# A change to a kernel

A Trainium2 kernel in raw Bass. Each change is traced through the code before it is run; then its result is given, and at the end why.

## The inputs

From the reference program:

~~~python
kernel_name = 'mk_recurrent_d1_jaxref_r8_d548a4'
~~~

The reference program's inputs, by name, type and shape:

~~~text
L0_attn_X: float32 [4, 1024, 128]
L0_attn_Wq: float32 [128, 1024]
L0_attn_Wk: float32 [128, 1024]
L0_attn_Wv: float32 [128, 1024]
L0_attn_Wpost: float32 [1024, 128]
L0_ffn_weight: float32 [128, 128]
L0_ffn_bias: float32 [128]
~~~

## The kernel

This version passes the check below. Parts that the changes do not touch are left out, as marked.

~~~python
from contextlib import ExitStack
import concourse.bass as bass
from concourse import mybir
def gated_attention_kernel(nc, x, wq, wk, wv, wpost, ffn_w, ffn_b, ident_in, neg_eye_in, out):
    F32, F32R = mybir.dt.float32, mybir.dt.float32r
    ALU, ACT, AX = mybir.AluOpType, mybir.ActivationFunctionType, mybir.AxisListType
    P = 128
    B, S, D = x.shape
    HD = wq.shape[1]
    DH = 64
    HP = HD // (2 * DH)
    NP = B * HP
    NT = B * S // P
    KT = S // P
    HALF = 512
    NS = 2 * NP
    QT = HALF // P
    NB = S // P
    QBK = 4
    SQ = 32
    LN_EPS, Q_EPS, Q_MAX, QB = 1e-5, 1e-30, 7.5, 32
    max_d = nc.dram_tensor("max_scratch", (2 * (HALF // P), P // SQ, SQ), F32, kind="Internal").ap()
    sum_d = nc.dram_tensor("sum_scratch", (2, P // SQ, SQ, HALF // SQ), F32, kind="Internal").ap()
    inv_d = nc.dram_tensor("inv_scratch", (2, HALF), F32, kind="Internal").ap()
    att_d = nc.dram_tensor("att_scratch", (NP, P, S), F32, kind="Internal").ap()
    x_t = x.rearrange("b (t p) d -> p (b t) d", p=P)
    out_t = out.rearrange("b (t p) d -> p (b t) d", p=P)
# ... lines 28 to 40 stand in the diff
                before.append(("turn_x", n - 1))
# ... lines 42 to 58 stand in the diff
        at = (s + 1, 2 * r + 4) if r < 2 else (s + 2, 2 * r - 4)
        return [(at[0], at[1] + i) for i in (0, 1)] if at[0] < NS else []
# ... lines 61 to 66 stand in the diff
    fill_number = {use: i for i, use in enumerate(u for u in FILLS if u[0] != "quant")}
    BY_VECTOR = ((0, 2, 4, 6), (0,))
    def by_vector(s, j):
        return 0 < s < NS - 1 and j in BY_VECTOR[s % 2]
    def order(s):
        return [j ^ 1 if by_vector(s, j - j % 2) else j for j in range(KT)]
    def exps_until(s, j):
        return KT * s + order(s).index(j) + 1
    def subtractions_until(s, j):
        done = sum(by_vector(e, i) for e in range(s) for i in range(KT))
        return done + sum(by_vector(s, i) for i in range(j + 1))
    own = [slice(0, DH), slice(DH, P)]
    halves = (slice(0, HALF), slice(HALF, S))
    with ExitStack() as ctx:
        sb = lambda n, s, d=F32: ctx.enter_context(nc.sbuf_tensor(n, s, d))
        sem = lambda n: ctx.enter_context(nc.semaphore(n))
        w_v = sb("w_v", [P, HD])
        xT = sb("xTs", [P, S])
        with ExitStack() as rounded:
            sbr = lambda n, s: rounded.enter_context(nc.sbuf_tensor(n, s, F32R))
            q_hi, q_lo = ([sbr(f"{n}{z}", [P, S]) for z in (0, 1)] for n in ("q_hi", "q_lo"))
            k_hi, k_lo = ([sbr(f"{n}{z}", [P, S]) for z in (0, 1)] for n in ("k_hi", "k_lo"))
            max_rows = [sbr(f"max_rows{z}", [P, HALF]) for z in (0, 1)]
            xT_hi, xT_lo = sbr("xT_hi", [P, S]), sbr("xT_lo", [P, S])
            wq_hi, wq_lo, wk_hi, wk_lo = (sbr(f"w{n}", [P, HD]) for n in ("q_hi", "q_lo", "k_hi", "k_lo"))
        q_hi_back, q_lo_back, k_hi_back = ([sb(f"{n}_back{z}", [P, S]) for z in (0, 1)] for n in ("q_hi", "q_lo", "k_hi"))
# ... lines 93 to 96 left out
        ones_r, minus_r = sb("ones_r", [P, P], F32R), sb("minus_r", [P, P], F32R)
# ... lines 98 to 100 left out
        with ExitStack() as early:
            first_rows = early.enter_context(nc.sbuf_tensor("first_rows", [P, HALF], F32R))
        raw = [sb(f"raw{z}", [P, HALF]) for z in (1, 0)][::-1]
        max_rep = [sb(f"max_rep{z}", [P, 2, HALF]) for z in (0, 1)]
        group_sums, sums = sb("group_sums", [P, 2 * HALF // SQ]), sb("sums", [P, P // SQ, 2 * HALF // P])
# ... lines 106 to 108 left out
        w_q, w_k = att[HP - 2], att[HP - 1]
        half_maxes = sb("half_maxes", [P, 2, QT, 2])
        ident = sb("ident2", [P, P])
        neg_eye = sb("neg_eye", [P, QT])
# ... lines 113 to 127 left out
        back = [flat(x_in), xT[:, :]] + [split_back[k][:, :] for k in range(6)]
# ... lines 129 to 135 left out
        TC = HALF // P
        NC = NT // TC
        scores = [ctx.enter_context(nc.psum_tensor(f"scores{u}", [P, 2, HALF], F32)) for u in (0, 1)]
        acc = ctx.enter_context(nc.psum_tensor("acc", [P, HALF], F32))
        peaks = ctx.enter_context(nc.psum_tensor("peaks", [P, 2, HALF], F32))
        extra = ctx.enter_context(nc.psum_tensor("extra", [P, HALF], F32))
        x_loaded, ident_loaded, consts_loaded = sem("x_loaded"), sem("ident_loaded"), sem("consts_loaded")
        ffn_w_loaded = sem("ffn_w_loaded")
        w0_loaded, w_loaded = sem("w0_loaded"), sem("w_loaded")
        x0_loaded = [sem(f"x0_loaded{k}") for k in (0, 1)]
        summed, means_ready, squared, centred = sem("summed"), sem("means_ready"), sem("squared"), sem("centred")
        var_summed, var_ready, root_ready = sem("var_summed"), sem("var_ready"), sem("root_ready")
        inverse_ready, refined, xn_ready = sem("inverse_ready"), sem("refined"), sem("xn_ready")
        block_maxima, block_scales, block_inverses = sem("block_maxima"), sem("block_scales"), sem("block_inverses")
        xT_ready = sem("xT_ready")
        blocks_step, unscaled, quant_step, w_quantised = sem("blocks_step"), sem("unscaled"), sem("quant_step"), sem("w_quantised")
        att_loaded = [sem(f"att_loaded{k}") for k in range(NP - HP)]
        x_loaded_back = [sem(f"x_loaded_back{c}") for c in range(NC)]
        wp_loaded, gated, gelu_done = sem("wp_loaded"), sem("gated"), sem("gelu_done")
        post_done, post_read, res_step, result_done, written = (sem(k) for k in ("post_done", "post_read", "res_step", "result_done", "written"))
        consts_set = sem("consts_set")
        first_filled = sem("first_filled")
        extra_filled, extra_read = sem("extra_filled"), sem("extra_read")
        peaks_filled, peaks_read = sem("peaks_filled"), sem("peaks_read")
        maxima_ready, maxima_turned = sem("maxima_ready"), sem("maxima_turned")
        max_stored, max_loaded, rep_loaded = sem("max_stored"), sem("max_loaded"), sem("rep_loaded")
        subtracted = sem("subtracted")
        group_summed = sem("group_summed")
        sums_stored, sums_loaded = sem("sums_stored"), sem("sums_loaded")
        combined, flat_inverted = sem("combined"), sem("flat_inverted")
        inv_stored, inv_loaded = sem("inv_stored"), sem("inv_loaded")
        highs_ready, lows_ready = sem("highs_ready"), sem("lows_ready")
        x_rounded, w_rounded, first_split = sem("x_rounded"), sem("w_rounded"), sem("first_split")
        x_split = sem("x_split")
        scores_ready, probs_ready, probs_summed = sem("scores_ready"), sem("probs_ready"), sem("probs_summed")
        pv_done, acc_read = sem("pv_done"), sem("acc_read")
        normalised = sem("normalised")
        stored = [sem(f"stored{k}") for k in range(HP)]
        block = ctx.enter_context(nc.Block())
        N_SET = 8
        N_WARM = 18
        first = {("x", 0, 0): scores[0][:, 0, :], ("q", 0, 0): acc[:, :], ("k", 0, 0): extra[:, :],
                 ("x", 0, 1): scores[0][:, 1, :], ("q", 0, 1): scores[1][:, 0, :], ("k", 0, 1): scores[1][:, 1, :]}
        FIRST = list(first)
        FIRST_PEAKS = (0, 2, 4, 6, 1, 3, 5, 7)
        parts = [(0, 0, NB // 2), (0, NB // 2, NB // 2)] + [(b, 0, NB) for b in range(1, B)]
        def part_of(b, k):
            return k if b == 0 else b + 1
        def high_number(use):
            name, n, half = use
            return 4 * n + 1 + ([("q", 0), ("k", 0), ("q", 1), ("k", 1)] if n == 0 else [("q", 0), ("k", 0), ("k", 1), ("q", 1)]).index((name, half))
        def above(eng, s, value):
            if value > 0:
                eng.wait_ge(s, value)
        def is_filled(eng, use):
            if use in first:
                eng.wait_ge(first_filled, FIRST.index(use) + 1)
            else:
                eng.wait_ge(extra_filled, fill_number[use] + 1)
        def bank(use):
            return first.get(use, extra[:, :])
        def is_read(eng, use):
            eng.wait_ge(extra_read, number[use] + 1)
        @block.sync
        def _(sp):
# ... lines 201 to 205 left out
            for w, src in ((w_q, wq), (w_k, wk), (w_v, wv)):
                sp.dma_start(w[:, 0:P], src[:, 0:P]).then_inc(w0_loaded, 16)
            sp.dma_start(ffn_in, ffn_w).then_inc(ffn_w_loaded, 16)
            sp.dma_start(ident[:, :], ident_in).then_inc(ident_loaded, 16)
            for w, src in ((w_q, wq), (w_k, wk), (w_v, wv)):
# ... lines 211 to 224 left out
            def store_maxima(s):
# ... lines 226 to 228 left out
                for g in range(P // SQ):
                    sp.dma_start(max_d[:, g, :], turned[g * SQ:g * SQ + 2 * QT, :]).then_inc(max_stored, 16)
            def load_maxima(s):
                sp.wait_ge(max_stored, 16 * (P // SQ) * s)
                above(sp, scores_ready, KT * (s - 1))
                for h in (0, 1):
                    sp.dma_start(max_rows[s % 2][h * DH:h * DH + 1, :].bitcast(F32),
                                 max_d[h * QT:(h + 1) * QT, :, :].rearrange("(a t) g q -> a (t g q)", a=1)).then_inc(max_loaded, 16)
# ... lines 237 to 245 left out
            def load_sums(s):
                sp.wait_ge(sums_stored, 16 * (s + 1))
                for h in (0, 1):
                    sp.dma_start(sums[own[h], :, :], sum_d[h].rearrange("g i b -> g (i b)").rearrange("g (r c) -> r g c", r=DH)).then_inc(sums_loaded, 16)
            def store_inverse(s):
                sp.wait_ge(flat_inverted, s + 1)
                above(sp, inv_loaded, 32 * s)
                sp.dma_start(inv_d.rearrange("h (r c) -> (h r) c", r=DH), sums_flat[:, :]).then_inc(inv_stored, 16)
            def spread_inverse(s):
                sp.wait_ge(inv_stored, 16 * (s + 1))
                above(sp, normalised, s - 1)
                for h in (0, 1):
                    sp.dma_start(inv[s % 2][own[h], :], inv_d[h:h + 1, :].broadcast_to([DH, HALF])).then_inc(inv_loaded, 16)
            load_next_x(1)
            for s in range(NS - 1):
# ... lines 261 to 272 left out
                for p in {NS - 8: (0,), NS - 3: (1, 2, 3), NS - 2: (4, 5, 6, 7)}.get(s, ()):
                    sp.wait_ge(stored[p], 32 * (B - 1))
                    sp.wait_ge(xn_ready, 2 * B)
# ... lines 276 to 320 left out
            sp.wait_ge(written, 16 * NC)
        @block.tensor
        def _(pe):
            mm = nc.tensor.matmul
            col = [(0, 0), (0, DH)]
            row = [(0, 0), (DH, 0)]
            def fill(use):
                if use in first:
                    return first[use], first_filled
                above(pe, extra_read, number[use])
                return extra[:, :], extra_filled
            def has_xT(b, half):
                if b == 0:
                    pe.wait_ge(xT_ready, half + 1)
# ... lines 335 to 359 stand in the diff
                w, filled = fill(use)
                pe.wait_ge(w_loaded if n > 0 else w0_loaded, 48)
                has_xT(n // HP, 1)
                for t in tiles:
                    for h in (0, 1):
                        tokens = half * HALF + t * P + h * DH
                        last = mm(w[own[h], t * P:(t + 1) * P], xT[:, tokens:tokens + DH], w_v[:, at:at + P],
                                  start=True, stop=True, tile_position=col[h])
                if tiles[-1] == QT - 1:
                    last.then_inc(filled, 1)
            def transpose_x(use):
                _, b, half = use
                w, filled = fill(use)
                pe.wait_ge(xn_ready, half + 1 if b == 0 else 2 * b + 2)
                for t in range(QT):
                    for h in (0, 1):
                        last = mm(w[own[h], t * P:(t + 1) * P], xn[b][:, half * QT + t, own[h]], ident[:, :],
                                  start=True, stop=True, tile_position=col[h])
                last.then_inc(filled, 1)
            def turn(use):
                w, filled = fill(use)
                pe.wait_ge(maxima_ready, use[1] + 1)
                for h in (0, 1):
                    last = mm(w[own[h], 0:P], maxes[:, h, :], ident[:, :], start=True, stop=True, tile_position=col[h])
                last.then_inc(filled, 1)
            def turn_square(use, src):
                w, filled = fill(use)
                if use[0] == "w":
                    pe.wait_ge(w_quantised, 1)
                else:
                    is_read(pe, ("quant", use[1]))
                for h in (0, 1):
                    last = mm(w[own[h], 0:P], src[:, own[h]], ident[:, :], start=True, stop=True, tile_position=col[h])
                last.then_inc(filled, 1)
            def ffn(use):
                w, filled = fill(use)
                is_read(pe, ("turn_x", use[1]))
                for h in (0, 1):
                    last = mm(w[own[h], 0:D], quant_T[:, own[h]], ffn_wT[:, :], start=True, stop=True, tile_position=col[h])
                last.then_inc(filled, 1)
            def run(use):
                kind = use[0]
                if kind in ("q", "k"):
                    project(use)
                elif kind == "v":
                    project_v(use)
                elif kind == "x":
                    transpose_x(use)
                elif kind == "turn":
                    turn(use)
                elif kind == "turn_x":
                    turn_square(use, quant[use[1] % 2][:, :])
                elif kind == "quant":
                    pass
                elif kind == "w":
                    turn_square(use, ffn_wq)
                else:
                    ffn(use)
            def peak(s, f):
                n, z = s // 2, (s // 2) % 2
                t, keys = (s % 2) * QT + f // 2, halves[f % 2]
                if f < 2 - s % 2:
                    pe.wait_ge(highs_ready, 4 * n + 2 + f + 2 * (s % 2))
                above(pe, peaks_read, 8 * s + f)
                for h in (0, 1):
# ... lines 425 to 432 stand in the diff
                    pe.wait_ge(lows_ready, 4)
                elif j == 0:
                    is_read(pe, ("kq"[s % 2], s // 2, 1))
                last_s, last_j = (s, j - 2) if j > 1 else (s - 1, KT - 2 + j)
                if last_s >= 0 and by_vector(last_s, last_j):
# ... lines 438 to 457 stand in the diff
                if k == 0:
                    above(pe, acc_read, s)
                    is_read(pe, ("v", s // 2, 1))
                pe.wait_ge(probs_ready, 8 * s + k + 1)
                for h in (0, 1):
                    last = mm(acc[own[h], :], vals[(s // 2) % 2][:, j, own[h]], probs[j][:, h, :],
                              start=(k == 0), stop=(k == KT - 1), tile_position=col[h])
                last.then_inc(pv_done, 1)
            def first_peak(i):
                f = FIRST_PEAKS[i]
                keys = halves[f % 2]
                pe.wait_ge(highs_ready, 2 if f % 2 == 0 else 4)
                above(pe, peaks_read, i - 1)
                for h in (0, 1):
                    last = mm((peaks if i % 2 == 0 else scores[0])[:, h, :], q_hi[0][own[h], f // 2 * P:(f // 2 + 1) * P],
                              k_hi[0][own[h], keys], start=True, stop=True, tile_position=row[h])
                last.then_inc(peaks_filled, 1)
            pe.wait_ge(consts_set, N_SET)
            for _ in range(N_WARM):
                mm(peaks[:, 0, :], ones_r[:, :], max_rows[0][:, :], start=True, stop=True)
# ... lines 478 to 487 left out
            project(("k", 0, 1))
            pe.wait_ge(lows_ready, 2)
            for i in range(3, 7):
                first_peak(i)
                project_v(("v", 0, 0), range(i - 3, i - 2))
            project_v(("v", 0, 1), range(0, 1))
            first_peak(7)
            project_v(("v", 0, 1), range(1, QT))
            turn(("turn", 0))
            for s in range(NS):
                for r in range(4):
                    before, behind = extras(s, r)
                    todo = fills(s, r)
# ... lines 501 to 507 stand in the diff
                        run(use)
                    if r > 0:
                        weigh(s, 2 * r - 2)
                        weigh(s, 2 * r - 1)
                    elif s > 0:
                        weigh(s - 1, 6)
                        weigh(s - 1, 7)
                    for at in todo[2:3]:
                        peak(*at)
                    for use in behind:
                        run(use)
                    for at in todo[3:]:
                        peak(*at)
            weigh(NS - 1, 6)
            weigh(NS - 1, 7)
            def post(p, half):
                b, h = p // HP, p % HP
                for t in range(TC):
                    for i in (0, 1):
                        tokens = half * HALF + t * P + i * DH
                        last = mm(scores[b % 2][own[i], half, t * D:(t + 1) * D], home[p][:, tokens:tokens + DH], wp[:, h, :],
                                  start=(h == 0 and t == 0), stop=(h == HP - 1 and t == TC - 1), tile_position=col[i])
                if h == HP - 1:
                    last.then_inc(post_done, 1)
# ... lines 532 to 537 left out
            for b in range(1, B):
                for half in (0, 1):
                    above(pe, post_read, 2 * b + half - 3)
# ... lines 541 to 544 left out
        def _(act):
# ... lines 546 to 550 left out
            def centre(b, part):
                act.wait_ge(means_ready, part_of(b, 0) + 1)
                for t in range(4 * part, 4 * part + 4):
                    last = sa.activation(x_in[:, t, :], x_in[:, t, :], ACT.Identity, bias=stats[:, 5, b, t:t + 1])
                if part == 1:
                    last.then_inc(centred, 1)
# ... lines 557 to 567 left out
            def scale_rows(b, part):
                act.wait_ge(refined, 4 * part_of(b, 0) + 4)
                for t in range(4 * part, 4 * part + 4):
                    last = sa.activation(xn[b][:, t, :], x_in[:, t, :], ACT.Copy, scale=stats[:, 3, b, t:t + 1])
                last.then_inc(xn_ready, 1)
            def unscale(t):
                act.wait_ge(block_inverses, t // NB + 1)
                act.wait_ge(extra_read, number["quant", t])
                for c in range(QBK):
                    last = sa.activation(extra[:, 2 * P + c * QB:2 * P + (c + 1) * QB], xn[t // NB][:, t % NB, c * QB:(c + 1) * QB],
                                         ACT.Copy, scale=blk_inv[:, t, c:c + 1])
                last.then_inc(unscaled, 1)
# ... lines 580 to 589 left out
            def copy_xT(use):
                _, b, half = use
                is_filled(act, use)
                sa.copy(xT[:, halves[half]], bank(use)).then_inc(xT_ready, 1)
            def copy_xT_later(use):
                _, b, half = use
                is_filled(act, use)
                sa.copy(xT[:, halves[half]], bank(use)).then_inc(extra_read, 1)
            def round_xT(use):
                _, b, half = use
                is_read(act, use)
                sa.copy(xT_hi[:, halves[half]], xT[:, halves[half]]).then_inc(x_rounded, 1)
            def high(use):
                name, n, half = use
                is_filled(act, use)
                dst = (q_hi if name == "q" else k_hi)[n % 2]
                sa.copy(dst[:, halves[half]], bank(use)).then_inc(highs_ready, 1)
            def copy_v(use):
                _, n, half = use
                is_filled(act, use)
                sa.copy(vals[n % 2][:, half * QT:(half + 1) * QT, :].rearrange("p t e -> p (t e)"), bank(use)).then_inc(extra_read, 1)
            def copy_square(use, dst):
                is_filled(act, use)
                sa.copy(dst[:, :], extra[:, 0:P]).then_inc(extra_read, 1)
            def copy_acc(s):
                act.wait_ge(pv_done, 8 * s + 8)
                above(act, normalised, s - 1)
                sa.copy(raw[s % 2][:, :], acc[:, :]).then_inc(acc_read, 1)
            def exps(s, k):
                j = order(s)[k]
                if by_vector(s, j):
                    act.wait_ge(subtracted, subtractions_until(s, j))
                    src = probs[j]
                else:
                    act.wait_ge(scores_ready, 8 * s + j + 1)
                    src = scores[j % 2]
                    if s > 0:
                        before = order(s - 1).index(j)
                        act.wait_ge(pv_done, 8 * (s - 1) + before + 1)
                        act.wait_ge(probs_summed, 7 * (s - 1) + max(1, before))
                sa.activation(probs[j][:, :, :], src[:, :, :], ACT.Exp, scale=DH ** -0.5).then_inc(probs_ready, 1)
# ... lines 631 to 637 left out
            for half in (0, 1):
                copy_xT(("x", 0, half))
                for name in "qk":
                    high((name, 0, half))
            act.wait_ge(xT_ready, 2)
            sa.copy(xT_hi[:, :], xT[:, :]).then_inc(x_rounded, 2)
            act.wait_ge(w0_loaded, 48)
            act.wait_ge(w_loaded, 48)
            for dst, weights in ((wq_hi, w_q), (wk_hi, w_k)):
                sa.copy(dst[:, :], weights[:, :]).then_inc(w_rounded, 1)
            for half in (0, 1):
                copy_v(("v", 0, half))
            for s in range(NS):
                n, half = s // 2, s % 2
                ahead = n + 1 < NP
                later = n // HP + 1
# ... lines 654 to 672 stand in the diff
                    if s == NS - 1 and r == 3:
# ... lines 674 to 691 stand in the diff
                        gates(n // HP - 1)
                    if later < B:
                        if half == 1 and r == 2 and n % HP == 2:
                            negate_means(part_of(later, 0))
                        if half == 1 and r > 1 and n % HP == 2:
                            centre(later, r - 2)
                        if half == 0 and r == 0 and n % HP == 3:
                            square(part_of(later, 0))
                        if half == 0 and r == 3 and n % HP == 3:
                            root(part_of(later, 0))
                        if half == 0 and r < 2 and n % HP == 4:
                            scale_rows(later, r)
            for p in range(HP):
                gelu(p)
# ... lines 706 to 708 left out
            gates(B - 1)
            for p in range(2 * HP, NP):
                gelu(p)
        @block.gpsimd
        def _(pool):
            gp = nc.gpsimd
            gp.memset(ones_r[:, :].bitcast(F32), 1.0).then_inc(consts_set, 1)
            gp.memset(minus_r[:, :].bitcast(F32), -1.0).then_inc(consts_set, 1)
            for z in (0, 1):
                gp.memset(max_rows[z][:, :].bitcast(F32), 0.0).then_inc(consts_set, 1)
# ... lines 719 to 722 left out
            def normalise(s):
# ... lines 724 to 726 left out
                above(pool, stored[p % HP], 32 * (p // HP))
                by_32 = lambda a: a.rearrange("p (b i) -> p b i", i=SQ)
                gp.tensor_tensor(by_32(att[p % HP][:, halves[s % 2]]), by_32(raw[s % 2][:, :]),
# ... lines 730 to 748 left out
            gp.tensor_tensor(xT_lo[:, :], xT[:, :], xT_hi[:, :], ALU.subtract).then_inc(first_split, 1)
            for k, (hi, lo, weights) in enumerate(((wq_hi, wq_lo, w_q), (wk_hi, wk_lo, w_k))):
                pool.wait_ge(w_rounded, k + 1)
                gp.tensor_tensor(lo[:, :], weights[:, :], hi[:, :], ALU.subtract).then_inc(first_split, 1)
            for s in range(NS):
                later = s // 2 // HP + 1
                for j in range(1, KT):
# ... lines 756 to 767 left out
                    before = probs[order(s)[0]] if j == 1 else prob_sum[s % 2]
                    gp.tensor_tensor(prob_sum[s % 2][:, :, :], before[:, :, :], probs[order(s)[j]][:, :, :], ALU.add).then_inc(probs_summed, 1)
# ... lines 770 to 774 left out
        def _(dve):
# ... lines 776 to 792 left out
            def centre_first(p):
                _, t0, nt = parts[p]
                rows = x_in[:, t0:t0 + nt, :]
                dve.wait_ge(means_ready, p + 1)
                v.tensor_tensor(rows, rows, stats[:, 5, 0, t0:t0 + nt].unsqueeze(2).broadcast_to([P, nt, D]), ALU.add).then_inc(centred, 1)
            def scale_first(p):
                _, t0, nt = parts[p]
# ... lines 800 to 822 left out
            def quantise(before, part, src, dst, q, g, tile, done_sem):
# ... lines 824 to 826 left out
                done = [before + (0, 3, 5, 8)[part] + (part > 0 and src is not None)]
                def step(ins):
                    ins.then_inc(quant_step, 1)
                    done[0] = done[0] + 1
                    dve.wait_ge(quant_step, done[0])
# ... lines 832 to 848 left out
            def quantise_tile(t, part):
                if part == 0:
                    dve.wait_ge(unscaled, t + 1)
                quantise(9 + 8 * t, part, None, quant[t % 2][:, :], extra[:, 2 * P:3 * P], extra[:, 3 * P:4 * P],
                         t, extra_read)
            def gate_argument(t):
                is_filled(dve, ("ffn", t))
                v.tensor_tensor(gate[:, t, :], extra[:, 0:D], bias[:, :], ALU.add).then_inc(extra_read, 1)
            def low(use):
                name, n, half = use
                z, cols = n % 2, halves[half]
                dve.wait_ge(highs_ready, high_number(use))
                hi, lo = (q_hi, q_lo) if name == "q" else (k_hi, k_lo)
                v.tensor_tensor(lo[z][:, cols], bank(use), hi[z][:, cols], ALU.subtract
                                ).then_inc(lows_ready if use in first else extra_read, 1)
            def low_x(use):
                _, b, half = use
                dve.wait_ge(x_rounded, 2 * b + half + 1)
                v.tensor_tensor(xT_lo[:, halves[half]], xT[:, halves[half]], xT_hi[:, halves[half]], ALU.subtract).then_inc(x_split, 1)
            def reduce_peaks(s, f):
                dve.wait_ge(peaks_filled, 8 * s + f + 1)
                if f == 0:
                    dve.wait_ge(maxima_ready, s)
                v.tensor_reduce(half_maxes[:, :, f // 2, f % 2], peaks[:, :, :], AX.X, ALU.max).then_inc(peaks_read, 1)
            def join_maxima(s):
                dve.wait_ge(peaks_read, 8 * s + 8)
                joined = maxes[:, :, 0:QT] if s == 0 else maxima[:, 0:2 * QT].rearrange("p (h t) -> p h t", h=2)
                v.tensor_reduce(joined, half_maxes[:, :, :, :], AX.X, ALU.max).then_inc(maxima_ready, 1)
            def turn_squares(s):
                dve.wait_ge(maxima_ready, s + 1)
                above(dve, max_stored, 16 * (s - 1))
                v.transpose(turned[:, :], maxima[:, :].bitcast(F32)).then_inc(maxima_turned, 1)
            def spread_first_rows():
                is_filled(dve, ("turn", 0))
                v.tensor_tensor(first_rows[:, :].rearrange("r (k p) -> r k p", k=QT),
                                extra[:, 0:P].unsqueeze(1).broadcast_to([P, QT, P]),
                                neg_eye[:, :].unsqueeze(2).broadcast_to([P, QT, P]), ALU.mult).then_inc(extra_read, 1)
            def first_reduce(i):
                f = FIRST_PEAKS[i]
                dve.wait_ge(peaks_filled, i + 1)
                v.tensor_reduce(half_maxes[:, :, f // 2, f % 2], (peaks if i % 2 == 0 else scores[0])[:, :, :], AX.X, ALU.max
                                ).then_inc(peaks_read, 1)
            def subtract_maxima(s, j):
# ... lines 892 to 894 left out
                before = order(s - 1).index(j)
                dve.wait_ge(pv_done, 8 * (s - 1) + before + 1)
                dve.wait_ge(probs_summed, 7 * (s - 1) + max(1, before))
                v.tensor_tensor(probs[j][:, :, :], scores[j % 2][:, :, :], max_rep[s % 2][:, :, :], ALU.subtract).then_inc(subtracted, 1)
            def fold_sums(s):
                dve.wait_ge(probs_summed, 7 * s + 7)
                above(dve, sums_stored, 16 * s)
                v.tensor_reduce(group_sums[:, :], prob_sum[s % 2][:, :, :].rearrange("p h (b i) -> p (h b) i", i=SQ), AX.X, ALU.add,
                                apply_transpose=True).then_inc(group_summed, 1)
            def invert_sums(s):
                dve.wait_ge(sums_loaded, 32 * (s + 1))
                above(dve, inv_stored, 16 * s)
# ... lines 907 to 926 left out
            low(("q", 0, 0))
            low(("k", 0, 0))
            for i in range(4):
                first_reduce(i)
            low(("q", 0, 1))
            low(("k", 0, 1))
            for i in range(4, 8):
                first_reduce(i)
            join_maxima(0)
            dve.wait_ge(consts_loaded, 32)
            spread_first_rows()
            for s in range(NS):
                n, half = s // 2, s % 2
# ... lines 940 to 945 stand in the diff
                        subtract_maxima(s, 2 * r)
                    if half == 1 and r == 1 and n > 0:
# ... lines 948 to 969 stand in the diff
                    if r == 0 and half == 0 and s > 1 and not False and s < NS - 2:
# ... lines 971 to 989 stand in the diff
                        invert_sums(NS - 2)
                    if s == 0 and r == 3:
                        block_max(0)
                    if s == 1 and r == 0:
                        block_inverse(0)
                    if later < B:
                        if half == 0 and r == 3 and n % HP == 2:
                            sum_rows(part_of(later, 0))
                        if half == 0 and r == 2 and n % HP == 3:
                            sum_squares(part_of(later, 0))
                        if half == 1 and r == 0 and n % HP == 3:
                            invert_root(part_of(later, 0))
                        if half == 0 and r == 3 and n % HP == 4:
                            block_max(later)
                        if half == 0 and r == 3 and n % HP == 5:
                            block_inverse(later)
            def result(c):
                b, half = c // 2, c % 2
                rows = xn[b][:, half * TC:(half + 1) * TC, :]
                as_rows = lambda a: a.rearrange("p (t d) -> p t d", d=D)
                dve.wait_ge(post_done, c + 1)
                v.tensor_tensor(rows, as_rows(scores[b % 2][:, half, :]), rows, ALU.add).then_inc(post_read, 1)
                dve.wait_ge(post_read, c + 1)
                dve.wait_ge(gated, b + 1)
                v.tensor_tensor(rows, rows, gate[:, c * TC:(c + 1) * TC, :], ALU.mult).then_inc(res_step, 1)
                dve.wait_ge(res_step, c + 1)
                dve.wait_ge(x_loaded_back[c], 16)
                v.tensor_tensor(rows, rows, as_rows(x_back[c]), ALU.add).then_inc(result_done, 1)
            gate_argument(NP - 1)
# ... lines 1019 to 1025 left out
def kernel(**inputs):
# ... lines 1027 to 1031 left out
    def add(name, a):
        arrays[name] = a
        args.append(nc.dram_tensor(name, a.shape, mybir.dt.from_np(a.dtype), kind="ExternalInput").ap())
# ... lines 1035 to 1042 left out
~~~

## The check

Each version is built for the chip and then run in the instruction-level simulator with its race detector on. The run must end, and the outputs must be finite and agree with the reference within bounds. A version can fail by a data race, a semaphore race, a deadlock, NaN or inf, wrong values, a read of memory that it has not written, or a refusal by the build. The simulator fills memory that was never written with NaN and refuses most reads of bytes that still belong to an earlier tile. The race detector takes semaphore waits and drains, with what follows from them, as order. Queue order serves between TensorE's matmuls and transposes, except in the row-tile case below; on another engine it does not order a compute instruction's write after an earlier compute instruction's read, whatever the distance. It also counts as data races, when nothing orders them, two engines on one PSUM bank and 32-partition quadrant, reads included; two matmuls from different row tiles of one tiling mode into one bank and quadrant; and two Pool instructions in which different Q7 cores both read or both write the same 16 partitions, the cores being counted from each operand's start partition. A wait on an engine's compute instruction covers its earlier compute instructions. Most reads of SBUF or PSUM bytes last written under another tensor's name are refused, padding included.

## Change 1, to the kernel above

~~~diff
--- before.py
+++ after.py
@@ -28,13 +28,9 @@
     def extras(s, r):
         n, half = s // 2, s % 2
         before, behind = [], []
-        if half == 0 and n + 1 < NP:
-            if s == 0 and r == 0:
-                before.append(("q", 1, 0))
-                behind.append(("k", 1, 0))
-            else:
-                before.append((("k", n + 1, 0), ("k", n + 1, 1), ("q", n + 1, 1), ("v", n + 1, 0))[r])
-            if r == 3:
+        if half == 0 and n + 1 < NP and r == 3:
+            (before if s > 0 else behind).append(("v", n + 1, 0))
+            if s > 0:
                 behind.append(("v", n + 1, 1))
         if half == 1:
             if r == 0 and n > 0:
@@ -42,17 +38,25 @@
                 behind.append(("ffn", n - 1))
             if r == 0 and n == 0:
                 before.append(("w",))
+                behind.append(("v", 1, 1))
             turned_now = n % HP == HP - 2 and n // HP + 1 < B
-            if r in (1, 3) and turned_now:
-                before.append(("x", n // HP + 1, r // 2))
+            if r == 1 and turned_now:
+                before.append(("x", n // HP + 1, 0))
+                behind.append(("x", n // HP + 1, 1))
             if r == 1:
                 behind.append(("quant", n))
-            if r == 3 and n + 2 < NP:
-                (behind if turned_now else before).append(("q", n + 2, 0))
             if s == NS - 1 and r == 3:
                 before.append(("turn_x", n))
                 behind.append(("ffn", n))
         return before, behind
+    def among(s, r):
+        n = s // 2
+        if s == 0:
+            return (("q", 1, 0), ("k", 1, 0), ("k", 1, 1), ("q", 1, 1))[r]
+        if s % 2 == 0 and n + 1 < NP and r < 3:
+            return (("k", n + 1, 0), ("k", n + 1, 1), ("q", n + 1, 1))[r]
+        if s % 2 == 1 and n + 2 < NP and r == 3:
+            return ("q", n + 2, 0)
     def fills(s, r):
         if s == 0 and r < 2:
             return [(1, 4 * r + i) for i in range(4)]
@@ -61,6 +65,7 @@
     FILLS = [("v", 0, 0), ("v", 0, 1), ("turn", 0)]
     for s in range(NS):
         for r in range(4):
+            FILLS += [among(s, r)] if among(s, r) else []
             for part in extras(s, r):
                 FILLS += part
     number = {use: i for i, use in enumerate(FILLS)}
@@ -335,25 +340,22 @@
                 else:
                     is_read(pe, ("x", b, 1))
             def project(use):
+                name, _, half = use
+                w, filled = fill(use)
+                weights = w_q if name == "q" else w_k
+                pe.wait_ge(w0_loaded, 48)
+                has_xT(0, half)
+                for h in (0, 1):
+                    last = mm(w[own[h], :], weights[:, h * DH:(h + 1) * DH], xT[:, halves[half]],
+                              start=True, stop=True, tile_position=col[h])
+                last.then_inc(filled, 1)
+            def projected(use, h, i):
                 name, n, half = use
-                z, at = n % 2, (n % HP) * P
-                w, filled = fill(use)
-                if n == 0:
-                    weights = w_q if name == "q" else w_k
-                    pe.wait_ge(w0_loaded, 48)
-                    has_xT(0, half)
-                    for h in (0, 1):
-                        last = mm(w[own[h], :], weights[:, h * DH:(h + 1) * DH], xT[:, halves[half]],
-                                  start=True, stop=True, tile_position=col[h])
-                else:
-                    if n // HP == 0:
-                        pe.wait_ge(first_split, 3)
-                    else:
-                        pe.wait_ge(x_split, 2 * (n // HP) - 1 + half)
-                    w_hi, w_lo = (wq_hi, wq_lo) if name == "q" else (wk_hi, wk_lo)
-                    for i, (left, right) in enumerate(((w_hi, xT_hi), (w_hi, xT_lo), (w_lo, xT_hi))):
-                        last = mm(w[:, :], left[:, at:at + P], right[:, halves[half]], start=(i == 0), stop=(i == 2))
-                last.then_inc(filled, 1)
+                at = (n % HP) * P
+                w_hi, w_lo = (wq_hi, wq_lo) if name == "q" else (wk_hi, wk_lo)
+                left, right = ((w_hi, xT_hi), (w_hi, xT_lo), (w_lo, xT_hi))[i]
+                return mm(extra[:, :], left[own[h], at:at + P], right[own[h], halves[half]],
+                          start=(h == 0 and i == 0), stop=(h == 1 and i == 2), tile_position=row[h])
             def project_v(use, tiles=range(QT)):
                 _, n, half = use
                 at = (n % HP) * P
@@ -425,8 +427,20 @@
                     last = mm(peaks[:, h, :], q_hi[z][own[h], t * P:(t + 1) * P], k_hi[z][own[h], keys],
                               start=True, stop=True, tile_position=row[h])
                 last.then_inc(peaks_filled, 1)
-            def score(s, j):
+            def scored(s, j, h, i):
                 z, qs, ks = (s // 2) % 2, halves[s % 2], slice(j * P, (j + 1) * P)
+                w = scores[j % 2]
+                if i < 3:
+                    left, right = ((k_hi, q_hi), (k_hi, q_lo), (k_lo, q_hi))[i]
+                    return mm(w[:, h, :], left[z][own[h], ks], right[z][own[h], qs], start=(i == 0),
+                              stop=(i == 2 and by_vector(s, j)), tile_position=row[h])
+                if s == 0 and j == 0:
+                    is_read(pe, ("turn", 0))
+                elif s > 0:
+                    pe.wait_ge(max_loaded, 32 * s)
+                sign, rows = (minus_r, max_rows[s % 2]) if s > 0 else (ones_r, first_rows)
+                return mm(w[:, h, :], sign[own[h], :], rows[own[h], :], start=False, stop=True, tile_position=row[h])
+            def score(s, j, use=None):
                 if j == 0 and s == 0:
                     pe.wait_ge(peaks_read, 8)
                 if j == 0 and s < 2:
@@ -438,20 +452,25 @@
                     pe.wait_ge(subtracted, subtractions_until(last_s, last_j))
                 elif last_s >= 0:
                     pe.wait_ge(probs_ready, exps_until(last_s, last_j))
-                w = scores[j % 2]
-                products = ((k_hi, q_hi), (k_hi, q_lo), (k_lo, q_hi))
-                for i, (left, right) in enumerate(products):
-                    for h in (0, 1):
-                        last = mm(w[:, h, :], left[z][own[h], ks], right[z][own[h], qs], start=(i == 0),
-                                  stop=(i == 2 and by_vector(s, j)), tile_position=row[h])
-                if not by_vector(s, j):
-                    if s == 0 and j == 0:
-                        is_read(pe, ("turn", 0))
-                    elif s > 0:
-                        pe.wait_ge(max_loaded, 32 * s)
-                    sign, rows = (minus_r, max_rows[s % 2]) if s > 0 else (ones_r, first_rows)
-                    for h in (0, 1):
-                        last = mm(w[:, h, :], sign[own[h], :], rows[own[h], :], start=False, stop=True, tile_position=row[h])
+                if use is None:
+                    for i in range(3 if by_vector(s, j) else 4):
+                        for h in (0, 1):
+                            last = scored(s, j, h, i)
+                else:
+                    above(pe, extra_read, number[use])
+                    if use[1] // HP == 0:
+                        pe.wait_ge(first_split, 3)
+                    else:
+                        pe.wait_ge(x_split, 2 * (use[1] // HP) - 1 + use[2])
+                    for i in range(3):
+                        projected(use, 0, i)
+                        scored(s, j, 1, i)
+                    scored(s, j, 0, 0)
+                    scored(s, j, 1, 3)
+                    for i in range(3):
+                        last = scored(s, j, 0, i + 1)
+                        done = projected(use, 1, i)
+                    done.then_inc(extra_filled, 1)
                 last.then_inc(scores_ready, 1)
             def weigh(s, k):
                 j = order(s)[k]
@@ -501,7 +520,7 @@
                     for at in todo[:1]:
                         peak(*at)
                     score(s, 2 * r)
-                    score(s, 2 * r + 1)
+                    score(s, 2 * r + 1, among(s, r))
                     for at in todo[1:2]:
                         peak(*at)
                     for use in before:
@@ -654,19 +673,17 @@
                 gates_now = n % HP == 1 and n > 1
                 for r in range(4):
                     if r == 0 and ahead and half == 1:
-                        copy_v(("v", n + 1, 1))
+                        copy_v(("v", n + 1, 1 if n > 0 else 0))
                     exps(s, 2 * r)
                     if n + 2 < NP and half == 1 and r == 3 and gates_now:
                         high(("q", n + 2, 0))
                     if not by_vector(s, 2 * r):
                         exps(s, 2 * r + 1)
-                    if s == 0 and r == 0:
-                        high(("q", 1, 0))
-                    if ahead and half == 0 and r < 3:
-                        high((("k", n + 1, 0), ("k", n + 1, 1), ("q", n + 1, 1))[r])
-                    if ahead and half == 0 and r == 3:
+                    if half == 0 and among(s, r):
+                        high(among(s, r))
+                    if ahead and half == 0 and r == 3 and n > 0:
                         copy_v(("v", n + 1, 0))
-                    if n + 2 < NP and half == 1 and r == 3 and not gates_now and not (n % HP == HP - 2 and later < B):
+                    if n + 2 < NP and half == 1 and r == 3 and not gates_now:
                         high(("q", n + 2, 0))
                     if half == 1 and r == 0 and n > 0:
                         copy_square(("turn_x", n - 1), quant_T)
@@ -674,18 +691,19 @@
                         copy_square(("turn_x", n), quant_T)
                     if s == 1 and r == 0:
                         copy_square(("w",), ffn_wT)
-                    if half == 1 and r in (1, 3) and n % HP == HP - 2 and later < B:
-                        copy_xT_later(("x", later, r // 2))
+                    if half == 1 and r == 1 and n % HP == HP - 2 and later < B:
+                        copy_xT_later(("x", later, 0))
                     if half == 1 and r == 2 and n % HP == HP - 2 and later < B:
                         round_xT(("x", later, 0))
-                    if half == 0 and r == 0 and n % HP == HP - 1 and later < B:
                         round_xT(("x", later, 1))
                     if by_vector(s, 2 * r):
                         exps(s, 2 * r + 1)
                     if r == 0 and s > 0:
                         copy_acc(s - 1)
-                    if half == 1 and r == 3 and n % HP == HP - 2 and later < B:
-                        high(("q", n + 2, 0))
+                    if s == 1 and r == 0:
+                        copy_v(("v", 1, 1))
+                    if half == 1 and r == 1 and n % HP == HP - 2 and later < B:
+                        copy_xT_later(("x", later, 1))
                     if half == 1 and r == 1:
                         unscale(n)
                     if half == 1 and r == 2 and gates_now:
@@ -940,6 +958,8 @@
                 ahead, later = n + 1 < NP, n // HP + 1
                 for r in range(4):
                     todo = fills(s, r)
+                    if half == 1 and r == 3:
+                        quantise_tile(n, 3)
                     for at in todo[:1]:
                         reduce_peaks(*at)
                     if by_vector(s, 2 * r):
@@ -948,22 +968,18 @@
                         gate_argument(n - 1)
                     if half == 1 and r == 2:
                         quantise_tile(n, 1)
-                    if half == 1 and r == 3:
-                        quantise_tile(n, 3)
                     for at in todo[1:2]:
                         reduce_peaks(*at)
-                    if s == 0 and r == 0:
-                        low(("q", 1, 0))
                     if r == 1 and s > 0 and s + 1 < NS:
                         join_maxima(s + 1)
                     if r == 1 and s > 1 and (half == 1 or False or s == NS - 2):
                         invert_sums(s - 2)
                     if FOLD_FIRST and r == FOLD_AT[half] and half == 1 and s < NS - 1:
                         fold_sums(s - 1)
-                    if ahead and half == 0 and r < 3 and s > 0:
-                        low((("k", n + 1, 0), ("k", n + 1, 1), ("q", n + 1, 1))[r])
+                    if half == 0 and among(s, r):
+                        low(among(s, r))
                     turned_now = n % HP == HP - 2 and later < B
-                    if n + 2 < NP and half == 1 and r == 3 and not turned_now:
+                    if n + 2 < NP and half == 1 and r == 3:
                         low(("q", n + 2, 0))
                     if r == 1 and s > 0 and s + 1 < NS:
                         turn_squares(s + 1)
@@ -971,19 +987,15 @@
                         invert_sums(s - 2)
                     for at in todo[2:]:
                         reduce_peaks(*at)
-                    if s == 0 and r < 3:
-                        low((("k", n + 1, 0), ("k", n + 1, 1), ("q", n + 1, 1))[r])
                     if r == 1 and s == 0:
                         join_maxima(1)
                         turn_squares(1)
-                    if half == 0 and r == 0 and n % HP == HP - 1 and later < B:
-                        low_x(("x", later, 1))
                     if half == 1 and r in (1, 2):
                         quantise_tile(n, 2 * r - 2)
                     if half == 1 and r == 2 and turned_now:
                         low_x(("x", later, 0))
                     if half == 1 and r == 3 and turned_now:
-                        low(("q", n + 2, 0))
+                        low_x(("x", later, 1))
                     if not (FOLD_FIRST and half == 1 and s < NS - 1) and r == (FOLD_AT[half] if s < NS - 1 else 1) and s > 0:
                         fold_sums(s - 1)
                     if r == 3 and s == NS - 1:
~~~

### Trace

1. The hunks, in order.
- `extras`: the q and k projections for `n > 0` leave `before`/`behind`. `("v",1,0)` moves behind at `s=0,r=3`, `("v",1,1)` moves to `s=1,r=0`, and the second `x` fill moves to `r == 1`. This alters the order of uses of bank `extra` and the numbering of `extra_filled` and `extra_read`.
- New `among(s, r)`: names one q/k projection per round.
- `FILLS`: `among(s, r)` is placed ahead of the extras of that round.
- `project` keeps only the `n == 0` path. New `projected(use, h, i)` writes `extra[:, :]` from 64-partition operands with `tile_position=row[h]`.
- `scored` is split out of `score`. `score(s, j, use)` interleaves `projected` (bank `extra`) with `scored` (banks of `scores[j % 2]`).
- The main TensorE loop passes `among(s, r)` to `score(s, 2r+1)`.
- ScalarE: `copy_v`, `high`, `copy_xT_later` and `round_xT` are moved.
- VectorE: `quantise_tile(n, 3)` moves to the top of the round, and `low` and `low_x` are moved.

2. What `projected` writes. The line is `mm(extra[:, :], left[own[h], at:at + P], right[own[h], halves[half]], start=(h == 0 and i == 0), stop=(h == 1 and i == 2), tile_position=row[h])`.
- `lhsT` is [64, 128] and `rhs` is [64, 512], so the output is [128, 512] fp32. That is 2 KiB per partition, the whole bank `extra` on all four quadrants.
- `row = [(0, 0), (DH, 0)]` matches the operand start partitions 0 and 64, so the operands are legal. The tile shape is the one the score matmuls use with float32r.
- The removed code did one K=128 matmul per product, so only one tile wrote the bank. Now row tile (0,0) and row tile (64,0), both in the 64-row mode, accumulate into the same bank.

3. The issue sequence for the first use, `s=0, r=0`, `score(0, 1, ("q",1,0))`. P is `projected` and S is `scored`.
- P(h0,i0) to `extra`, S(h1,0) to `scores[1][:,1]`, P(h0,1), S(h1,1), P(h0,2), S(h1,2).
- Then S(h0,0) to `scores[1][:,0]`, S(h1,3), S(h0,1), P(h1,0) to `extra`, S(h0,2), P(h1,1), S(h0,3), P(h1,2).
- Each score bank is written by one row tile only: `w[:, h, :]` always goes with `row[h]`. Odd `j` is never `by_vector`, since `BY_VECTOR` holds even numbers only, so `i = 3` is always due and each score group gets its `stop`.

4. Does anything order P(h0,2) on row tile 0 before P(h1,0) on row tile 64, both in `extra`?
- None of P(h0,0..2) carries `then_inc`. The only increments in the block are `done.then_inc(extra_filled, 1)` on P(h1,2) and `last.then_inc(scores_ready, 1)` on S(h0,3), both after P(h1,0).
- The waits between the two groups sit inside `scored(..., 3)`. For `s > 0` the wait is `pe.wait_ge(max_loaded, 32 * s)`, a DMA semaphore. Its `load_maxima(s)` waits on `max_stored` and on `scores_ready >= KT * (s - 1)`, which concern earlier steps and none of these matmuls.
- For `s=0, j=1` neither branch fires (`j == 0` is false, `s > 0` is false), so no wait at all stands between the groups.
- No drain is issued. The four score matmuls in between give distance only.
- The Trainium skill, "PSUM — Partial Sum Buffer", states that different row tiles cannot access one bank at the same time and that software must synchronise them. It also reports a collision error or wrong sums from such writes.
- The check drops queue order across row tiles and counts two matmuls from different row tiles of one tiling mode into one bank and quadrant as a race. P(h0,2) and P(h1,0) are such a pair, unordered, on the very first use.

5. Is that point reached? Here is everything before `score(0,1)`.
- `above(pe, extra_read, number[use])` has `number[("q",1,0)] = 3`. It needs `copy_v` twice on ScalarE before the loop and `spread_first_rows` on VectorE. All three depend only on the earlier fills `("v",0,0)`, `("v",0,1)` and `("turn",0)`.
- `pe.wait_ge(first_split, 3)` needs the three GpSimd subtractions, which follow `x_rounded` and `w_rounded` ahead of the loops.
- `peak(1, 0)` and `score(0, 0)` come earlier and keep their waits.
- The block therefore runs at the start of step 0, and the pair in step 4 executes on every schedule.

6. Counts of `highs_ready` at `s=0`. `high` now runs q10, k10, k11, q11 at `r` = 0 to 3. `high_number` for `n=1` gives 5, 6, 7, 8 in the order q0, k0, k1, q1, which agrees.
- Peaks issued during `s=0` are (1, 0..7) at `r` < 2, which need `highs_ready >= 4`.
- At `r=2` they are (2,0) and (2,1), which need 6 and 7. k11 is filled in `score(0,5)`. By lines 520 to 525, `todo[:1]` = (2,0) comes before it and needs 6, which was given at `r=1`. `todo[1:2]` = (2,1) comes after it and needs 7, given by `high(k11)` after `exps(0,5)`. No cycle forms.

7. Order of `extra_read` around `s=0,r=3` and `s=1,r=0`.
- FILLS runs q11 (6), v10 (7), w (8), v11 (9), quant0 (10).
- The readers are `low(q11)` on VectorE, then on ScalarE at `s=1,r=0` `copy_v(("v",1,0))`, `copy_square(("w",))` and `copy_v(("v",1,1))`. Each waits on its fill, and each fill waits on the previous read.
- `unscale(0)` waits for `extra_read >= 10`. The order matches the numbering.

8. Odd `s`, `r=3`. `score(s,7,("q",n+2,0))` waits for the quant read, which `quantise_tile(n, 3)` gives.
- That call now precedes `reduce_peaks` and `subtract_maxima(s, 6)` on VectorE and depends on parts 0 to 2 at `r` = 1, 2. The body of `quantise` is partly left out, so the part that increments `extra_read` cannot be confirmed.

9. The `turned_now` step.
- `("q", n+2, 0)` has `(n+2) // HP = later` and waits for `x_split >= 2*later - 1`, which `low_x(("x", later, 0))` gives at `r=2`.
- `xT_hi` half 1 is overwritten by `round_xT` at `r=2`, after `is_read` of the x fill, which follows the last projections of the old batch.
- `low_x` for half 1 at `r=3` precedes k half 1 at the next even step, which needs `x_split >= 2*later`. These counts close.

10. Values. The six products sum the two K halves of each of the three hi/lo terms, with `start` on the first only. The other `start` flags fall on the `scores` banks and do not clear bits in `extra`. In program order the sum equals the old one up to rounding.

11. Weighing. The semaphore counts traced in steps 5 to 9 close, apart from the unseen lines of `quantise`, which matter only later than `s=0`. The fault of step 4 is certain on every schedule and is met at the first `score(0, 1, ("q",1,0))`: row tiles (0,0) and (64,0) write bank `extra` with only queue order between them. The forecast is a data race on PSUM bank `extra`.

Verdict before the run: it fails with a data race (chance of passing: 14 in 100).

### Result

The version failed with a data race.

~~~text
PsumBankConflict: PSUM bank conflict (core 0): PE WRITE(extra) and the earlier PE WRITE(extra) both use PSUM bank 7, partitions 0-31, and nothing orders them: the earlier instruction is PE instruction #91 and engine PE is only synchronized with PE instructions through #76. PSUM collision: two Tensor Engine matmuls from different row tiles (stationary operands at SBUF partitions 0 and 64, tiling mode 64x128) write the same PSUM bank quadrant (partitions 0-127 and 0-127) without ordering. The PE array runs different row tiles of one tiling mode concurrently; on trn2 this is NRT error 1004 (PSUM_COLLISION) at 4 or more fp32 columns per matmul and silently wrong sums at 1-2 columns.
Prior Instruction I-2028 :  PE Matmult out=[dt.float32@extra_set:[[512, 128], [1, 512]]] in=[dt.float32r@xT_hi_set:[[1024, 64], [1, 512]], dt.float32r@wq_lo_set+128:[[1024, 64], [1, 128]]] start_tensor_calc=False stop_tensor_calc=False tile_size=(64, 128) tile_position=(0, 0) 
Current Instruction I-2033 :  PE Matmult out=[dt.float32@extra_set:[[512, 128], [1, 512]]] in=[dt.float32r@xT_hi_set+65536:[[1024, 64], [1, 512]], dt.float32r@wq_hi_set+65664:[[1024, 64], [1, 128]]] start_tensor_calc=False stop_tensor_calc=False tile_size=(64, 128) tile_position=(64, 0) 
~~~

## Trying a fix

Step 4 found this fault. `wq_lo_set` at tile position (0, 0) in I-2028 is P(h0,2), and `wq_hi_set` at (64, 0) in I-2033 is P(h1,0). Both write `extra`, bank 7. PE is synchronized only through #76, not #91, so P(h0,2) needs a counted completion awaited before P(h1,0).

~~~diff
--- before.py
+++ after.py
@@ -166,4 +166,5 @@
         max_stored, max_loaded, rep_loaded = sem("max_stored"), sem("max_loaded"), sem("rep_loaded")
         subtracted = sem("subtracted")
+        half_projected = sem("half_projected")
         group_summed = sem("group_summed")
         sums_stored, sums_loaded = sem("sums_stored"), sem("sums_loaded")
@@ -464,8 +465,10 @@
                         pe.wait_ge(x_split, 2 * (use[1] // HP) - 1 + use[2])
                     for i in range(3):
-                        projected(use, 0, i)
+                        first_half = projected(use, 0, i)
                         scored(s, j, 1, i)
+                    first_half.then_inc(half_projected, 1)
                     scored(s, j, 0, 0)
                     scored(s, j, 1, 3)
+                    pe.wait_ge(half_projected, sum(u[0] in ("q", "k") for u in FILLS[:number[use] + 1]))
                     for i in range(3):
                         last = scored(s, j, 0, i + 1)
~~~

The wait covers P(h0,2) and the two products before it, so every write from row tile 64 follows every write from row tile 0. The next use of `extra` is ordered by `extra_read`. The count is one per q or k use in `FILLS`, all of which come from `among`, in issue order, so it cannot deadlock. One semaphore is added. The remaining risk is a later fault in the moved readers or the unseen part of `quantise`. Chance of passing: 82 in 100.

The patched version passed the check.

The run confirms that the wait between the two halves removes the conflict and that the version passes; it was not run on a chip. The patch cures the fault and keeps the interleaving. The wait also holds back `scored(s, j, 0, 1)`, which needs no such order: it could stand directly before `projected(use, 1, 0)`.

## Why change 1 failed

The rule that decides the case stands in the message and in the Trainium skill, "PSUM — Partial Sum Buffer": software must synchronise different row tiles that write one bank.

Before the change, the K=128 projection wrote `extra` from one tile, and the score pairs gave each row tile its own bank `w[:, h, :]`.

On trn2 overlapping writes of 512 columns raise error 1004. Whether the two intervening tile-0 matmuls keep this pair apart on a chip was not run.

The trace in hindsight. Step 4 decided it and named the reported pair, with the four matmuls between them listed in step 3.

Step 5 is false in "All three depend only on the earlier fills": `spread_first_rows` also stands behind `dve.wait_ge(consts_loaded, 32)`, and both `copy_v` calls behind `act.wait_ge(w_loaded, 48)`. The result shows that the point was reached anyway. The counts of steps 5 to 7 (3; 5 to 8; 6 to 10) recount correctly.

Step 8 rested on left-out lines of `quantise`. The failing run stopped at `s=0`, before any `quantise_tile` call. The patched version keeps `quantise_tile(n, 3)` where the change put it and passed, so that doubt is settled for the check. Step 8 is also false in naming `subtract_maxima(s, 6)`: for odd `s`, `BY_VECTOR[1]` is `(0,)`, so `by_vector(s, 6)` is false and that call is not issued.

To carry over. When matmuls from different row tiles of one tiling mode write one PSUM bank and quadrant, as when a K=128 matmul is split into row tiles, check that a semaphore wait or a drain that covers the last matmul of one tile stands before the first matmul of the other tile; matmuls placed in between do not give that order.
